# A change to a kernel

A Trainium2 kernel in Tile for eight cores. Each change is traced through the code before it is run; then its result is given, and at the end why.

## The inputs

From the reference program:

~~~python
kernel_name = 'mk_prb_d1_jaxref_r4_faa65b'
~~~

The reference program's inputs, by name, type and shape, before any split over the cores:

~~~text
L0_attn_x: bfloat16 [16, 512, 256]
L0_attn_Wq: bfloat16 [512, 256]
L0_attn_Wkv_down: bfloat16 [64, 256]
L0_attn_Wk_up: bfloat16 [512, 64]
L0_attn_Wv_up: bfloat16 [512, 64]
L0_attn_Wo: bfloat16 [256, 512]
L0_ffn_w_gate: bfloat16 [704, 256]
L0_ffn_w_up: bfloat16 [704, 256]
L0_ffn_w_down: bfloat16 [256, 704]
~~~

## The kernel

This version passes the check below.

~~~python
import concourse.bass as bass
from concourse import mybir
from concourse.kernels.custom_comms.mesh import tile_mesh_allgather_device
from concourse.libnrt import PhysicalAddress, get_dma_mask_from_physical, logical_to_physical_core_id
F32 = mybir.dt.float32
F16 = mybir.dt.float16
BF = mybir.dt.bfloat16
I32 = mybir.dt.int32
U16 = mybir.dt.uint16
A = mybir.AluOpType
AF = mybir.ActivationFunctionType
X = mybir.AxisListType.X
ALL = ("core_a", "core_b", "hbm")
GROUPS = [list(range(8))]
NT = 8
NH = 16
P1 = 3
ET = mybir.EngineType
MANUAL = {ET.PE, ET.DVE, ET.Activation, ET.SP}
NORM_ON_ACT = range(8)
def input_shard_spec():
    return {
        "L0_attn_x": (ALL, None, None),
        "L0_ffn_w_gate": (("core_a", "core_b"), "hbm"),
        "L0_ffn_w_up": (("core_a", "core_b"), "hbm"),
        "L0_ffn_w_down": (ALL, None),
    }
def gather_on_rank0(tc, cc, recv, out, mine):
    for arm in tc.SwitchCoreId([mybir.EngineType.Pool]):
        me = arm.logical % 8
        phys = [logical_to_physical_core_id(arm.logical - me + r, arm.node_id_4, trn_type="TRN2") for r in range(8)]
        masks = [get_dma_mask_from_physical(p, phys[0]) for p in phys]
        to = PhysicalAddress.from_phys(phys[0])
        cc.remote_dma(out[:, me], mine, remote_sem=recv, pid=to.pnc, routing_id=to.rid, dma_engine_mask=masks[me])
        if me == 0:
            cc.wait_inc(recv, sum(m.bit_count() for m in masks), acquire=[out])
def v16(ap):
    return ap.rearrange("p (b j) -> p b j", j=16)
def ajb(ap):
    return ap.rearrange("p (a j b) -> p a j b", a=4, j=16)
def bc(ap):
    return ap.rearrange("p (a b) -> p a b", a=4)[:, :, None, :].to_broadcast([128, 4, 16, 11])
MAGIC = 1.5 * 2.0**22
S14 = 2.0**14
def fp4_round(nc, y):
    yu = y.bitcast(U16)
    nc.vector.tensor_scalar(yu, yu, 255, None, A.add)
    nc.vector.tensor_scalar(yu, yu, 0xFE00, None, A.bitwise_and)
def fp4_exponent(nc, y, e):
    nc.vector.tensor_scalar(e.bitcast(I32), y.bitcast(I32), 0x7F800000, None, A.bitwise_and)
    nc.vector.tensor_scalar(e, e, 1.0, MAGIC, A.max, A.mult)
def fp4_grid(nc, y, e, y3, out, scale_bc):
    nc.gpsimd.tensor_tensor(y, y, e, A.add)
    nc.gpsimd.tensor_tensor(y, y, e, A.subtract)
    return nc.gpsimd.tensor_tensor(out, y3, scale_bc, A.mult)
def kernel(tc, ins, outs):
    nc = tc.nc
    out = outs[0]
    x = ins["L0_attn_x"]
    with (
        tc.sbuf_pool(name="const", bufs=1) as cp,
        tc.sbuf_pool(name="work", bufs=2) as wp,
        tc.sbuf_pool(name="pexp", bufs=3) as ep,
        tc.psum_pool(name="psA", bufs=2) as pA,
        tc.psum_pool(name="psB", bufs=3) as pB,
        tc.psum_pool(name="psC", bufs=3) as pC,
        tc.manual_schedule(engines=MANUAL),
    ):
        due, clock = [], [0]
        def later(n, f, *a):
            due.append((clock[0] + n, f, a))
        def tick():
            now = [d for d in due if d[0] <= clock[0]]
            due[:] = [d for d in due if d[0] > clock[0]]
            for _, f, a in now:
                f(*a)
            clock[0] += 1
        warm = cp.tile([128, 512], BF, name="warm")
        nc.vector.memset(warm[:], 0.0)
        neg = cp.tile([1, 512], F16, name="neg")
        nc.vector.memset(neg[:], -1.0)
        LT = [cp.tile([128, 1024], F16, name=f"LT{i}") for i in range(2)]
        QA = [cp.tile([128, 8, 512], F16, name=f"QA{i}") for i in range(2)]
        LR = [slice(0, 64), slice(64, 128)]
        ZR = [slice(64, 128), slice(0, 64)]
        OR = [slice(64, 65), slice(0, 1)]
        wz = warm[:].bitcast(F16)
        for i, eng in enumerate((nc.vector, nc.gpsimd)):
            eng.memset(LT[i][ZR[i], :], 0.0)
            eng.memset(QA[i][ZR[i], 0:1, :], 0.0)
        def neg_rows():
            for i in range(2):
                nc.sync.dma_start(
                    out=LT[i][OR[i], :].rearrange("p (a n) -> p a n", a=2),
                    in_=neg[:, None, :].to_broadcast([1, 2, 512]),
                )
        def zero_qa(g, n):
            for i in range(2):
                nc.sync.dma_start(out=QA[i][ZR[i], g : g + n, :], in_=wz[ZR[i], None, :].to_broadcast([64, n, 512]))
        xb = cp.tile([128, NT, 256], BF, name="xb")
        xf = x[:, :, :].rearrange("b (t p) d -> p (b t) d", p=128)
        nc.sync.dma_start(out=xb[:, 0:2, :], in_=xf[:, 0:2, :])
        nc.scalar.dma_start(out=xb[:, 2:4, :], in_=xf[:, 2:4, :])
        wkv = cp.tile([64, 256], BF, name="wkv")
        nc.scalar.dma_start(out=wkv[:], in_=ins["L0_attn_Wkv_down"][:, :])
        wk = cp.tile([128, 4, 64], BF, name="wk")
        nc.scalar.dma_start(out=wk[:], in_=ins["L0_attn_Wk_up"][:, :].rearrange("(k p) m -> p k m", p=128))
        wq = cp.tile([128, 4, 256], BF, name="wq")
        nc.scalar.dma_start(out=wq[:], in_=ins["L0_attn_Wq"][:, :].rearrange("(k p) m -> p k m", p=128))
        for i in range(2, 4):
            nc.sync.dma_start(out=xb[:, 2 * i : 2 * i + 2, :], in_=xf[:, 2 * i : 2 * i + 2, :])
        wgu = cp.tile([88, 4, 128], BF, name="wgu")
        nc.sync.dma_start(out=wgu[:, 0:2, :], in_=ins["L0_ffn_w_gate"][:, :].rearrange("(h p) c -> p h c", p=88))
        nc.sync.dma_start(out=wgu[:, 2:4, :], in_=ins["L0_ffn_w_up"][:, :].rearrange("(h p) c -> p h c", p=88))
        wd = cp.tile([32, 704], BF, name="wd")
        nc.sync.dma_start(out=wd[:], in_=ins["L0_ffn_w_down"][:, :])
        neg_rows()
        zero_qa(1, 3)
        wv = cp.tile([128, 4, 64], BF, name="wv")
        nc.sync.dma_start(out=wv[:], in_=ins["L0_attn_Wv_up"][:, :].rearrange("(k p) m -> p k m", p=128))
        wo = cp.tile([128, 2, 512], BF, name="wo")
        nc.sync.dma_start(out=wo[:], in_=ins["L0_attn_Wo"][:, :].rearrange("(k p) m -> p k m", p=128))
        zero_qa(4, 4)
        mhalf = cp.tile([128, 4], F32, name="mhalf")
        nc.vector.memset(mhalf[:], -0.5)
        idf = cp.tile([128, 128], F32, name="idf")
        nc.gpsimd.memset(idf[:], 0.0)
        nc.gpsimd.affine_select(
            out=idf[:], in_=idf[:], compare_op=A.not_equal, fill=1.0, base=0,
            pattern=[[-1, 128]], channel_multiplier=1,
        )
        idh = cp.tile([128, 128], F16, name="idh")
        idb = cp.tile([128, 128], BF, name="idb")
        dummy = cp.tile([128, 4], F32, name="dummy")
        nc.scalar.activation(dummy[:], mhalf[:], AF.Exp)
        Ln = cp.tile([128, NT, 65], F16, name="Ln")
        nc.gpsimd.memset(Ln[:, :, 64:65], 1.0)
        def warm_up(n):
            for _ in range(n):
                pwm = pB.tile([128, 512], F32, name="pwm", tag="B")
                nc.tensor.matmul(pwm[:], warm[:, 0:128], warm[:], start=True, stop=True)
        st = cp.tile([128, NT, 6], F32, name="st")
        mv = cp.tile([128, NT, 2], F32, name="mv")
        rstd = cp.tile([128, NT], F32, name="rstd")
        nmean = cp.tile([128, NT], F32, name="nmean")
        xn = cp.tile([128, NT, 256], F16, name="xn")
        xn32 = cp.tile([128, NT, 256], F32, name="xn32")
        xnT = cp.tile([128, 2, 1024], F16, name="xnT")
        def ln_stats(t0):
            for t in range(t0, t0 + 4):
                nc.vector.bn_stats(st[:, t, :], xb[:, t, :])
                if t > t0:
                    nc.vector.bn_aggr(mv[:, t - 1, :], st[:, t - 1, :])
            nc.vector.bn_aggr(mv[:, t0 + 3, :], st[:, t0 + 3, :])
        def ln_rstd(hb):
            sl = slice(4 * hb, 4 * hb + 4)
            nc.vector.tensor_scalar(rstd[:, sl], mv[:, sl, 1], 1e-5, None, A.add)
            nc.gpsimd.tensor_tensor(rstd[:, sl], rstd[:, sl], mhalf[:], A.pow)
        def ln_xn(t):
            nc.vector.tensor_scalar(xn[:, t, :], xb[:, t, :], mv[:, t, 0:1], rstd[:, t : t + 1], A.subtract, A.mult)
        def ln_nmean(hb):
            sl = slice(4 * hb, 4 * hb + 4)
            nc.vector.scalar_tensor_tensor(nmean[:, sl], mv[:, sl, 0], -1.0, rstd[:, sl], A.mult, A.mult)
        def xn_transpose(hb):
            ts = range(4 * hb, 4 * hb + 4)
            for k in range(2):
                pt = pC.tile([128, 4, 128], F16, name="pt", tag="C")
                for t in ts:
                    nc.tensor.transpose(pt[:, t - 4 * hb, :], xn[:, t, k * 128 : k * 128 + 128], idh[:])
                nc.scalar.copy(xnT[:, k, hb * 512 : hb * 512 + 512], pt[:].rearrange("p a b -> p (a b)"))
        wkvT = cp.tile([128, 2, 128], F16, name="wkvT")
        Mw = cp.tile([128, 2, 4, 128], F16, name="Mw")
        def weights_qk():
            pw = pC.tile([128, 2, 64], BF, name="pw", tag="C")
            for k in range(2):
                nc.tensor.transpose(pw[:, k, :], wkv[:, k * 128 : k * 128 + 128], idb[0:64, 0:64])
            nc.scalar.copy(wkvT[:, :, 0:64], pw[:])
            nc.scalar.copy(wkvT[:, :, 64:128], pw[:])
            for par in range(2):
                pm = pA.tile([128, 2, 4, 64], F32, name="pm", tag="A")
                for mt in range(2):
                    for pr in range(4):
                        nc.tensor.matmul(
                            pm[:, mt, pr, :],
                            wq[64 * par : 64 * par + 64, pr, mt * 128 : mt * 128 + 128],
                            wk[64 * par : 64 * par + 64, pr, :],
                            start=True, stop=True,
                        )
                nc.scalar.mul(Mw[:, :, :, 64 * par : 64 * par + 64], pm[:], 0.125)
        def latents(b):
            tk = slice(b * 512, b * 512 + 512)
            pl = pA.tile([128, 512], F32, name="pl", tag="A")
            for k in range(2):
                nc.tensor.matmul(pl[:], wkvT[:, k, :], xnT[:, k, tk], start=(k == 0), stop=(k == 1))
            nc.vector.tensor_copy(LT[0][0:64, tk], pl[0:64, :])
            return lambda: nc.scalar.copy(LT[1][64:128, tk], pl[64:128, :])
        def latents_n(b):
            pn = pA.tile([128, 4, 64], F32, name="pn", tag="A")
            for t in range(4):
                for k in range(2):
                    nc.tensor.matmul(
                        pn[:, t, :], xnT[:, k, (4 * b + t) * 128 : (4 * b + t + 1) * 128], wkvT[:, k, 0:64],
                        start=(k == 0), stop=(k == 1),
                    )
            nc.scalar.copy(Ln[:, 4 * b : 4 * b + 4, 0:64], pn[:])
        def queries(g, between=None):
            b, pr = divmod(g, 4)
            pq = pC.tile([128, 512], F32, name="pq", tag="C")
            for k in range(2):
                nc.tensor.matmul(
                    pq[:], Mw[:, k, pr, :], xnT[:, k, b * 512 : b * 512 + 512], start=(k == 0), stop=(k == 1)
                )
            nc.scalar.copy(QA[0][0:64, g, :], pq[0:64, :])
            if between:
                between()
            nc.scalar.copy(QA[1][64:128, g, :], pq[64:128, :])
        wguq = cp.tile([88, 4, 128], F16, name="wguq")
        wdq = cp.tile([32, 704], F16, name="wdq")
        wsend = cp.tile([128, 544], F16, name="wsend")
        wall = cp.tile([128, 8, 544], F16, name="wall")
        nc.gpsimd.memset(wsend[64:128, 512:544], 0.0)
        wspec = {
            "gu": (88, 32, wgu[:].rearrange("p a b -> p (a b)")),
            "d": (32, 44, wd[:]),
        }
        wst = {}
        for tag, (P, NB, _) in wspec.items():
            F = NB * 16
            wst[tag] = [
                cp.tile([P, n], d, name=f"w{i}_{tag}") for i, (n, d) in enumerate(((NB, F32), (NB, F32), (F, F16)))
            ]
        def wq_scale(tag):
            P, NB, w = wspec[tag]
            nc.vector.tensor_reduce(wst[tag][0][:], v16(w), X, A.max, apply_absolute_value=True)
        def wq_inv(tag):
            P, NB, w = wspec[tag]
            am, iv, y = wst[tag]
            nc.vector.tensor_scalar(am[:], am[:], S14 / 6.0, 1e-12 * S14, A.mult, A.max)
            nc.vector.reciprocal(iv[:], am[:])
            nc.gpsimd.tensor_tensor(v16(y[:]), v16(w), iv[:, :, None].to_broadcast([P, NB, 16]), A.mult)
        def wq_round(tag):
            am, _, y = wst[tag]
            fp4_round(nc, y[:])
            if tag == "gu":
                nc.gpsimd.tensor_tensor(
                    v16(wguq[:].rearrange("p a b -> p (a b)")), v16(y[:]),
                    am[:, :, None].to_broadcast([88, 32, 16]), A.mult,
                )
            else:
                nc.vector.tensor_tensor(
                    wdq[:].rearrange("p (a j b) -> p a b j", a=4, j=16),
                    y[:].rearrange("p (a b j) -> p a b j", a=4, j=16),
                    am[:].rearrange("p (a b) -> p a b", a=4)[:, :, :, None].to_broadcast([32, 4, 11, 16]), A.mult,
                )
        def send_gu():
            pg = pC.tile([128, 4, 88], F16, name="pg", tag="C")
            for i in range(4):
                nc.tensor.transpose(pg[:, i, :], wguq[:, i, :], idh[0:88, 0:88])
            nc.vector.tensor_copy(
                wsend[:, 0:352].rearrange("p (m j b) -> p m j b", m=2, j=16),
                pg[:].rearrange("p a b -> p (a b)").rearrange("p (m b j) -> p m j b", m=2, j=16),
            )
        def send_d():
            pd = pC.tile([128, 6, 32], F16, name="pd", tag="C")
            for c in range(6):
                n = 128 if c < 5 else 64
                nc.tensor.transpose(pd[0:n, c, :], wdq[:, c * 128 : c * 128 + n], idh[0:32, 0:32])
            ds = wsend[:, 352:544].rearrange("p (c o) -> p c o", c=6)
            nc.vector.tensor_copy(ds[:, 0:5, :], pd[:, 0:5, :])
            nc.vector.tensor_copy(ds[0:64, 5, :], pd[0:64, 5, :])
            later(1, send_all)
        def send_all():
            tile_mesh_allgather_device(tc, wall[:], wsend[:], "R p f -> S p R f", replica_groups=GROUPS)
        wak = wall[:].rearrange("p (a k) n -> p a k n", k=2)
        def w_up(m, k, hf):
            return wak[:, 2 * hf : 2 * hf + 2, k, 176 * m : 176 * m + 176]
        def w_down(c):
            return wall[:, :, 352 + 32 * c : 384 + 32 * c]
        woT = cp.tile([128, 4, 256], BF, name="woT")
        BT = cp.tile([128, 4, 256], F16, name="BT")
        def weights_vo(step):
            if step == 0:
                pwo = pC.tile([128, 4, 256], BF, name="pwo", tag="C")
                for dt_ in range(4):
                    for ot in range(2):
                        nc.tensor.transpose(
                            pwo[:, dt_, ot * 128 : ot * 128 + 128], wo[:, ot, dt_ * 128 : dt_ * 128 + 128], idb[:]
                        )
                nc.scalar.copy(woT[:], pwo[:])
                return
            half = step - 1
            pb = pC.tile([128, 2, 256], F32, name="pb", tag="C")
            for par in range(2):
                ps = slice(64 * par, 64 * par + 64)
                for i in range(2):
                    pr = 2 * half + i
                    nc.tensor.matmul(pb[ps, i, :], wv[ps, pr, :], woT[ps, pr, :], start=True, stop=True)
            nc.scalar.copy(BT[:, 2 * half : 2 * half + 2, :], pb[:])
        xq = cp.tile([128, NT, 256], F16, name="xq")
        xqT = cp.tile([128, 2, 1024], F16, name="xqT")
        def normal_x(t2):
            for t in (t2, t2 + 1):
                nc.scalar.activation(
                    xn32[:, t, :], xb[:, t, :], AF.Identity, bias=nmean[:, t : t + 1], scale=rstd[:, t : t + 1]
                )
        quant_ops = {}
        fl = "p t (b j) -> p (t b) j"
        qx = {}
        def qx_am(t2):
            am = wp.tile([128, 32], F32, name="am_x", bufs=4)
            nc.vector.tensor_reduce(
                am[:], xn32[:, t2 : t2 + 2, :].rearrange(fl, j=16), X, A.max, apply_absolute_value=True
            )
            qx[t2] = am
        def qx_y(t2):
            am = qx[t2]
            nc.vector.tensor_scalar(am[:], am[:], 1.0 / 6.0, 1e-12, A.mult, A.max)
            iv = wp.tile([128, 32], F32, name="iv_x", bufs=4)
            nc.vector.reciprocal(iv[:], am[:])
            y = wp.tile([128, 512], F32, name="y_x", bufs=4)
            nc.gpsimd.tensor_tensor(
                v16(y[:]), xn32[:, t2 : t2 + 2, :].rearrange(fl, j=16), iv[:, :, None].to_broadcast([128, 32, 16]),
                A.mult,
            )
            qx[t2] = am, y
        def qx_e(t2):
            am, y = qx[t2]
            e = wp.tile([128, 512], F32, name="e_x", bufs=3)
            fp4_exponent(nc, y[:], e[:])
            quant_ops[t2] = fp4_grid(
                nc, y[:], e[:], v16(y[:]), xq[:, t2 : t2 + 2, :].rearrange(fl, j=16),
                am[:, :, None].to_broadcast([128, 32, 16]),
            )
        def xq_transpose(t2):
            px = pC.tile([128, 2, 2, 128], F16, name="px", tag="C")
            for i in range(2):
                for k in range(2):
                    nc.tensor.transpose(px[:, k, i, :], xq[:, t2 + i, k * 128 : k * 128 + 128], idh[:])
            nc.scalar.copy(xqT[:, :, t2 * 128 : t2 * 128 + 256], px[:].rearrange("p k t c -> p k (t c)"))
        On = cp.tile([128, NT, 512], F16, name="On")
        OT = cp.tile([128, 4, 1024], F16, name="OT")
        mcs, PTs, pos_ = {}, {}, {}
        def head(h):
            g, par = divmod(h, 2)
            return g, par, g // 4, g % 4
        def s_max(h, qt):
            g, par, b, pr = head(h)
            if par == 0 and qt == 0:
                mcs[g] = wp.tile([128, 2, 4], F16, name="mc", bufs=3)
            ps = pB.tile([128, 512], F32, name="ps", tag="B")
            nc.tensor.matmul(
                ps[:], QA[par][:, g, qt:512:4], LT[par][:, b * 512 : b * 512 + 512], start=True, stop=True
            )
            return g, par, qt, ps
        def s_max_reduce(g, par, qt, ps):
            nc.vector.tensor_reduce(mcs[g][:, par, qt : qt + 1], ps[:], X, A.max)
            if qt == 3:
                nc.sync.dma_start(out=QA[par][OR[par], g, :], in_=mcs[g][:, par, :])
        def scores(h, kt):
            g, par, b, pr = head(h)
            if kt == 0:
                PTs[h] = ep.tile([128, 4, 512], F16, name="PT")
            sT = pA.tile([128, 512], F32, name="sT", tag="A")
            ks = slice((4 * b + kt) * 128, (4 * b + kt) * 128 + 128)
            nc.tensor.matmul(sT[:], LT[par][:, ks], QA[par][:, g, :], start=True, stop=True)
            nc.scalar.activation(PTs[h][:, kt, :], sT[:], AF.Exp)
        def av(h, qt):
            g, par, b, pr = head(h)
            if qt == 0:
                pos_[h] = pC.tile([128, 4, 65], F32, name="po", tag="C")
            for kt in range(4):
                nc.tensor.matmul(
                    pos_[h][:, qt, :], PTs[h][:, kt, qt * 128 : qt * 128 + 128], Ln[:, 4 * b + kt, :],
                    start=(kt == 0), stop=(kt == 3),
                )
            if qt == 3:
                rl = wp.tile([128, 4], F32, name="rl", bufs=4)
                nc.vector.reciprocal(rl[:], pos_[h][:, :, 64])
                later(1, norm, h, rl)
        def norm(h, rl):
            g, par, b, pr = head(h)
            po = pos_[h]
            hh = 2 * pr + par
            if h in NORM_ON_ACT:
                for q in range(4):
                    nc.scalar.mul(On[:, 4 * b + q, hh * 64 : hh * 64 + 64], po[:, q, 0:64], rl[:, q : q + 1])
            else:
                nc.vector.tensor_tensor(
                    On[:, 4 * b : 4 * b + 4, hh * 64 : hh * 64 + 64], po[:, :, 0:64],
                    rl[:, :, None].to_broadcast([128, 4, 64]), A.mult,
                )
            if h % 2 == 1:
                later(2, o_transpose, h // 2)
        def o_transpose(g):
            b, pr = divmod(g, 4)
            pot = pC.tile([128, 4, 128], F16, name="pot", tag="C")
            for qt in range(4):
                nc.tensor.transpose(pot[:, qt, :], On[:, 4 * b + qt, pr * 128 : pr * 128 + 128], idh[:])
            nc.scalar.copy(OT[:, pr, b * 512 : b * 512 + 512], pot[:].rearrange("p a b -> p (a b)"))
        def scores2(s, i):
            qh, h = s // 4, 12 + s % 4
            g, par, b, pr = head(h)
            if i == 0:
                PTs[NH + s] = ep.tile([128, 4, 256], F16, name="PT2")
            pool, tag = (pA, "A") if s < 2 or i == 0 else (pB, "B")
            sT = pool.tile([128, 2, 256], F32, name="sT2", tag=tag)
            for k in range(2):
                ks = slice((4 + 2 * i + k) * 128, (4 + 2 * i + k) * 128 + 128)
                nc.tensor.matmul(
                    sT[:, k, :], LT[par][:, ks], QA[par][:, g, 256 * qh : 256 * qh + 256], start=True, stop=True
                )
            nc.scalar.activation(PTs[NH + s][:, 2 * i : 2 * i + 2, :], sT[:], AF.Exp)
        def av2(s, i):
            if i == 0:
                pos_[NH + s] = pC.tile([128, 2, 65], F32, name="po2", tag="C")
            po = pos_[NH + s]
            for kt in range(4):
                nc.tensor.matmul(
                    po[:, i, :], PTs[NH + s][:, kt, i * 128 : i * 128 + 128], Ln[:, 4 + kt, :],
                    start=(kt == 0), stop=(kt == 3),
                )
            if i == 1:
                rl = wp.tile([128, 2], F32, name="rl2", bufs=4)
                nc.vector.reciprocal(rl[:], po[:, :, 64])
                later(1, norm2, s, rl)
        def norm2(s, rl):
            qh, hh_ = s // 4, 4 + s % 4
            po = pos_[NH + s]
            t0 = 4 + 2 * qh
            if s < 0:
                for q in range(2):
                    nc.scalar.mul(On[:, t0 + q, hh_ * 64 : hh_ * 64 + 64], po[:, q, 0:64], rl[:, q : q + 1])
            else:
                nc.vector.tensor_tensor(
                    On[:, t0 : t0 + 2, hh_ * 64 : hh_ * 64 + 64], po[:, :, 0:64],
                    rl[:, :, None].to_broadcast([128, 2, 64]), A.mult,
                )
            if s % 2 == 1:
                later(2, o_transpose2, 2 + s % 4 // 2, qh)
        def o_transpose2(pr, qh):
            t0 = 4 + 2 * qh
            pot = pC.tile([128, 2, 128], F16, name="pot2", tag="C")
            for q in range(2):
                nc.tensor.transpose(pot[:, q, :], On[:, t0 + q, pr * 128 : pr * 128 + 128], idh[:])
            nc.scalar.copy(OT[:, pr, t0 * 128 : t0 * 128 + 256], pot[:].rearrange("p a b -> p (a b)"))
        hh = cp.tile([128, NT, 704], F16, name="hh")
        mine = cp.tile([128, NT, 256], BF, name="mine")
        acc = cp.tile([128, 4, 256], F32, name="acc")
        hqT_s = {}
        hq_s = [cp.tile([128, 768], BF, name=f"hq{i}") for i in range(3)]
        for i in range(3):
            nc.gpsimd.memset(hq_s[i][:, 704:768], 0.0)
        def ffn_up(t, hf):
            pgu = []
            for m, pool, tag in ((0, pA, "A"), (1, pC, "C")):
                p2 = pool.tile([128, 2, 176], F32, name="p2" + tag, tag=tag)
                for k in range(2):
                    nc.tensor.matmul(
                        p2[:], xqT[:, k, t * 128 : t * 128 + 128], w_up(m, k, hf), start=(k == 0), stop=(k == 1)
                    )
                pgu.append(p2)
            sg = wp.tile([128, 2, 176], F32, name="sg", bufs=3)
            nc.scalar.activation(sg[:], pgu[0][:], AF.Silu)
            later(1, ffn_h, t, hf, sg, pgu)
        def ffn_h(t, hf, sg, pgu):
            nc.vector.scalar_tensor_tensor(
                hh[:, t, 352 * hf : 352 * hf + 352].rearrange("p (a n) -> p a n", a=2),
                sg[:], 2.0**-7, pgu[1][:], A.mult, A.mult,
            )
        def ffn_quant(t):
            hm = wp.tile([128, 44], F32, name="hm", bufs=5)
            nc.vector.tensor_reduce(
                hm[:], hh[:, t, :].rearrange("p (a j b) -> p a b j", a=4, j=16), X, A.max, apply_absolute_value=True
            )
            later(1, ffn_quant1, t, hm)
        def ffn_quant1(t, hm):
            nc.vector.tensor_scalar(hm[:], hm[:], 2.0**21 / 6.0, 1e-12 * 2.0**14, A.mult, A.max)
            hi = wp.tile([128, 44], F32, name="hi", bufs=4)
            nc.vector.reciprocal(hi[:], hm[:])
            later(1, ffn_quant2, t, hm, hi)
        def ffn_quant2(t, hm, hi):
            hi16 = wp.tile([128, 44], F16, name="hi16", bufs=4)
            nc.vector.tensor_scalar(hi16[:], hi[:], 128.0, 60000.0, A.mult, A.min)
            yh = wp.tile([128, 704], F16, name="yh", bufs=3)
            nc.gpsimd.tensor_tensor(ajb(yh[:]), ajb(hh[:, t, :]), bc(hi16[:]), A.mult)
            later(2, ffn_quant3, t, hm, yh)
        def ffn_quant3(t, hm, yh):
            fp4_round(nc, yh[:])
            nc.gpsimd.tensor_tensor(ajb(hq_s[t % 3][:, 0:704]), ajb(yh[:]), bc(hm[:]), A.mult)
        def hq_transpose(t):
            pht = pC.tile([128, 6, 128], BF, name="pht", tag="C")
            for c in range(6):
                nc.tensor.transpose(pht[:, c, :], hq_s[t % 3][:, c * 128 : c * 128 + 128], idb[:])
            hqT = wp.tile([128, 6, 128], BF, name="hqT", bufs=4)
            if t < 4:
                nc.scalar.copy(hqT[:], pht[:])
            else:
                nc.vector.tensor_copy(hqT[:], pht[:])
            hqT_s[t] = hqT
        def ffn_down(t, prs):
            hqT = hqT_s.pop(t)
            pf = pC.tile([128, 256], F32, name="pf", tag="C")
            nc.tensor.matmul(pf[:], idb[:], xb[:, t, :], start=True, stop=False)
            for pr in prs:
                nc.tensor.matmul(pf[:], OT[:, pr, t * 128 : t * 128 + 128], BT[:, pr, :], start=False, stop=False)
            pf3 = pf[:].rearrange("p (r o) -> p r o", r=8)
            for c in range(6):
                nc.tensor.matmul(pf3, hqT[:, c, :], w_down(c), start=False, stop=(c == 5))
            if len(prs) == 4:
                nc.scalar.copy(mine[:, t, :], pf[:])
            else:
                nc.scalar.copy(acc[:, t - 4, :], pf[:])
        pf2s = {}
        def attn_out(t, prs):
            if prs[0] == 0:
                pf2s[t] = pB.tile([128, 256], F32, name="pf2", tag="B")
            pf = pf2s[t]
            for pr in prs:
                nc.tensor.matmul(
                    pf[:], OT[:, pr, t * 128 : t * 128 + 128], BT[:, pr, :], start=(pr == 0), stop=(pr == 3)
                )
            if prs[-1] == 3:
                nc.vector.tensor_tensor(mine[:, t, :], pf[:], acc[:, t - 4, :], A.add)
        of = out[:, :, :].rearrange("(r b) (t p) d -> p r b t d", r=8, p=128)
        CH = ((0, 2), (2, 2), (4, 2), (6, 1), (7, 1))
        evs = {t0: cp.tile([128, 8, n, 256], BF, name=f"every{t0}") for t0, n in CH}
        def clear_out():
            with tc.issue_after(quant_ops[6].ins):
                for e in evs.values():
                    nc.gpsimd.memset(e[:].bitcast(F32), 0.0)
        def send_out(i):
            t0, n = CH[i]
            gather_on_rank0(tc, cc, cc.sems[i], evs[t0][:], mine[:, t0 : t0 + n, :])
            if t0 < 6:
                later(6, store_out, i)
            else:
                store_out(i)
        def store_out(i):
            t0, n = CH[i]
            for t in range(n):
                nc.sync.dma_start(out=of[:, :, t0 // 4, t0 % 4 + t, :], in_=evs[t0][:, :, t, :])
        maxes = [(h, qt) for h in range(NH) for qt in range(4)]
        pend = []
        def next_max(n=1):
            for _ in range(n):
                if maxes:
                    pend.append(s_max(*maxes.pop(0)))
        def reduce_max(n=2):
            for _ in range(n):
                if pend:
                    s_max_reduce(*pend.pop(0))
        warm_up(9)
        nc.vector.tensor_copy(idb[:], idf[:])
        nc.vector.tensor_copy(idh[:], idf[:])
        weights_qk()
        warm_up(3)
        ln_stats(0)
        ln_rstd(0)
        wq_scale("gu")
        ln_nmean(0)
        normal_x(0)
        for t in range(4):
            ln_xn(t)
        xn_transpose(0)
        wq_inv("gu")
        qx_am(0)
        qx_y(0)
        lt1 = latents(0)
        queries(0, lt1)
        wq_round("gu")
        qx_e(0)
        next_max(3)
        normal_x(2)
        reduce_max(1)
        next_max(1)
        reduce_max(1)
        queries(1)
        next_max(1)
        reduce_max(2)
        next_max(2)
        wq_scale("d")
        wq_inv("d")
        send_gu()
        latents_n(0)
        qx_am(2)
        reduce_max(1)
        next_max(1)
        tick()
        qx_y(2)
        reduce_max(1)
        next_max(1)
        ln_stats(4)
        ln_rstd(1)
        tick()
        later(0, wq_round, "d")
        later(0, queries, 2)
        later(1, qx_e, 2)
        later(1, ln_nmean, 1)
        later(2, send_d)
        later(1, normal_x, 4)
        later(2, qx_am, 4)
        later(3, qx_y, 4)
        later(3, xq_transpose, 0)
        later(3, normal_x, 6)
        later(4, queries, 3)
        later(5, qx_am, 6)
        later(6, qx_e, 4)
        later(6, qx_y, 6)
        later(7, xq_transpose, 2)
        later(8, qx_e, 6)
        for t in range(4, 8):
            later(8 + (t - 4), ln_xn, t)
        later(11, xq_transpose, 4)
        later(13, xn_transpose, 1)
        later(15, xq_transpose, 6)
        later(17, lambda: latents(1)())
        later(19, latents_n, 1)
        later(20, queries, 4)
        for h in range(P1):
            for i in range(4):
                scores(h, i)
                reduce_max()
                if i == 3:
                    for qt in range(4):
                        later(2 + qt, av, h, qt)
                tick()
                next_max()
        later(4, clear_out)
        for t in range(NT):
            for hf in range(2):
                ffn_up(t, hf)
                reduce_max()
                tick()
                if (2 * t + hf) % 4 != 3:
                    next_max()
        for n in range(1, 4):
            later((0, 1, 6, 11)[n], queries, 4 + n)
        for n in range(3):
            later((14, 16, 18)[n], weights_vo, n)
        with tc.collective(replica_groups=GROUPS, shared_outs=[e[:] for e in evs.values()], sems=len(CH)) as cc:
            for i in range(NT):
                t = (i + 4) % 8
                q = 4 * i + 1
                later(q, ffn_quant, t)
                later(q + 8, hq_transpose, t)
                d = q + 11
                later(d, ffn_down, t, range(4 if t < 4 else 0))
                if t in (1, 3):
                    later(d + 1, send_out, t // 2)
            n0 = 4 * (8 - P1)
            later(n0 + 26, attn_out, 6, range(2))
            later(n0 + 27, attn_out, 7, range(2))
            later(n0 + 30, attn_out, 4, range(4))
            later(n0 + 31, attn_out, 5, range(4))
            later(n0 + 32, send_out, 2)
            for h in range(P1, 12):
                for i in range(4):
                    scores(h, i)
                    reduce_max()
                    if i == 3:
                        for qt in range(4):
                            later(2 + qt, av, h, qt)
                    tick()
                    next_max()
            for s in range(8):
                for i in range(2):
                    scores2(s, i)
                    reduce_max()
                    if i == 1:
                        for q in range(2):
                            later(2 + q, av2, s, q)
                    tick()
                    next_max()
            while due:
                tick()
            for t in (6, 7):
                attn_out(t, range(2, 4))
                send_out(t - 3)
~~~

## The check

Each version is built for the chip and then run in the instruction-level simulator with its race detector on. The run must end, and the outputs must be finite and agree with the reference within bounds. A version can fail by a data race, a semaphore race, a deadlock, NaN or inf, wrong values, a read of memory that it has not written, or a refusal by the build. The simulator fills memory that was never written with NaN and refuses most reads of bytes that still belong to an earlier tile. Tile gives a tile its slot at its first write; tiles of one tag take their slots in the order in which the code first writes them, while other ready work may be reordered; a deadlock over slots is found when the kernel is built. The race detector takes semaphore waits and drains, with what follows from them, as order. Queue order serves between TensorE's matmuls and transposes, except in the row-tile case below; on another engine it does not order a compute instruction's write after an earlier compute instruction's read, whatever the distance. It also counts as data races, when nothing orders them, two engines on one PSUM bank and 32-partition quadrant, reads included; two matmuls from different row tiles of one tiling mode into one bank and quadrant; and two Pool instructions in which different Q7 cores both read or both write the same 16 partitions, the cores being counted from each operand's start partition. A wait on an engine's compute instruction covers its earlier compute instructions. Most reads of SBUF or PSUM bytes last written under another tensor's name are refused, padding included.

## Change 1, to the kernel above

~~~diff
--- before.py
+++ after.py
@@ -452,7 +452,7 @@
             nc.gpsimd.memset(hq_s[i][:, 704:768], 0.0)
         def ffn_up(t, hf):
             pgu = []
-            for m, pool, tag in ((0, pA, "A"), (1, pC, "C")):
+            for m, pool, tag in ((0, pC, "C"), (1, pA, "A")):
                 p2 = pool.tile([128, 2, 176], F32, name="p2" + tag, tag=tag)
                 for k in range(2):
                     nc.tensor.matmul(
~~~

### Trace

1. The diff has one hunk, in `ffn_up`. The tuple becomes `((0, pC, "C"), (1, pA, "A"))`. The gate product (m=0) moves from pool pA (tag A, 2 slots) to pC (tag C, 3 slots). The up product (m=1) moves from pC to pA. Tile names become "p2C" for gate and "p2A" for up. The shape stays [128, 2, 176] F32, and no index or semaphore is named.

2. Operands. `p2` is 352 fp32 = 1408 bytes per partition, inside one 2 KiB bank whichever pool supplies it. The pools still come to 2+3+3 = 8 banks. `pgu` is still appended in the order m=0, m=1, so `pgu[0]` remains the gate read by `AF.Silu` and `pgu[1]` the up operand of `scalar_tensor_tensor`. That instruction has one PSUM tensor input (`sg` is SBUF), which the Trainium skill's PSUM page allows. Values are unchanged.

3. Accumulation. Each p2 is one group, `start=(k == 0), stop=(k == 1)`, alone in its own bank. The matmul with `start` clears whatever bits an earlier tenant left, so nothing stale is added.

4. Lifetimes. The gate tile is last read by Silu, emitted inside the same `ffn_up` call. The up tile is last read by `ffn_h`, queued through `later(1, ffn_h, ...)`. Tag C therefore holds its p2 for a shorter time than before, while tag A, with only 2 slots, now holds one across a tick. Question: does any other A tile get written while two up tiles are unread?

5. Clock. It starts at 0, and two `tick()` calls precede the `later(0, wq_round, "d")` block, so that block is queued at clock 2. `later(17, lambda: latents(1)())` is due at 19, `later(19, latents_n, 1)` at 21. The loop of P1=3 heads ticks 12 times, at clocks 2 to 13. The ffn loop starts at 14; trip j calls `ffn_up` at clock 14+j, then ticks.

6. First trips. j=0 at clock 14: up(0) takes an A slot, the last scores having been drained by Exp, and `ffn_h`(0) is due at 15. Tick 14 does not run it. j=1 at clock 15: up(1) takes the other slot; tick 15 emits `ffn_h`(0). j=2: up(2) reuses up(0)'s slot after `ffn_h`(0), which is emitted earlier on DVE. By themselves the ffn trips close with two slots.

7. Middle trip, j=5 (t=2, hf=1), clock 19. Up(4) was written at clock 18 with its `ffn_h` due at 19; up(5) has just been written. Both A slots are held. Tick 19 builds `now` in list order and `due` keeps insertion order. `latents(1)` was appended at clock 2, `ffn_h`(4) at clock 18, so `latents(1)` runs first.

8. `latents(1)` takes `pl` with `tag="A"`. Its first matmul needs up(4)'s slot, which is free only when `ffn_h`(4) has read it on DVE. Next, `nc.vector.tensor_copy(LT[0][0:64, tk], pl[0:64, :])` is emitted on DVE, which reads `pl`. `ffn_h`(4) is emitted on DVE after it.

9. Can DVE run `ffn_h`(4) ahead of the copy? `MANUAL` contains `ET.DVE` and `ET.PE`, passed to `tc.manual_schedule(engines=MANUAL)`, so these engines keep the written order; the Trainium skill also gives VectorE as a strict FIFO. The cycle is: copy waits for the `pl` matmul; that matmul waits for up(4)'s release; the release waits for `ffn_h`(4); `ffn_h`(4) stands behind the copy. Before the change the A tile was released by Silu, already emitted on ACT, so no such cycle existed.

10. Remaining places. At tick 21 `latents_n(1)` takes an A tile ahead of `ffn_h`(6), but its reader is `nc.scalar.copy` on ACT; PE merely waits on DVE there, and no loop appears from that alone. After the ffn loop, at clock 30, up(14) was drained at tick 29 and up(15) is drained at tick 30, between `scores(3, 0)` and `scores(3, 1)`, so these trips go through.

11. Weighing. Values, banks and operands hold. The cycle in steps 7 to 9 involves only fixed orders and two slots, so it is met on every schedule. The forecast is a slot deadlock, found as the kernel is built.

Verdict before the run: it deadlocks (chance of passing: 4 in 100).

### Result

The version deadlocked.

~~~text
concourse.bass_interp.DeadlockException: Deadlock detected!
Tile pl_717 (needed by I-718, InstMatmult from kernel.py::194) is waiting for a slot of tag 'A' of pool 'psA' (bufs=2); all of that tag's slots are held by p2A_688, p2A_711.
If the tiles on a line above must be live at the same time, raise bufs= for their tag or give some of them another tag.
Core 0, ins I-719, InstMatmult from kernel.py::194 deadlocked waiting for instruction I-718, InstMatmult from kernel.py::194 to start in instruction I-719
Core 0, ins I-720, InstTensorCopy from kernel.py::195 deadlocked waiting for instruction I-719, InstMatmult from kernel.py::194 to complete in instruction I-720
Core 0, ins I-721, InstTensorCopy from kernel.py::196 deadlocked waiting for instruction I-720, InstTensorCopy from kernel.py::195 to complete in instruction I-721
Core 0, ins I-721, InstTensorCopy from kernel.py::196 deadlocked waiting for instruction I-719, InstMatmult from kernel.py::194 to complete in instruction I-721
Core 0, ins I-722, InstTensorScalarPtr from kernel.py::466 deadlocked waiting for instruction I-720, InstTensorCopy from kernel.py::195 to start in instruction I-722
Core 0, ins I-723, InstActivation from kernel.py::386 deadlocked waiting for instruction I-721, InstTensorCopy from kernel.py::196 to start in instruction I-723
Core 0, ins I-724, InstActivation from kernel.py::386 deadlocked waiting for instruction I-723, InstActivation from kernel.py::386 to start in instruction I-724
Core 0, ins I-725, InstActivation from kernel.py::386 deadlocked waiting for instruction I-723, InstActivation from kernel.py::386 to start in instruction I-725
Core 0, ins I-726, InstActivation from kernel.py::386 deadlocked waiting for instruction I-724, Ins
~~~

## Trying a fix

Steps 7 to 9 found this: pl_717 wants the slot of p2A_688, I-720 is its DVE copy, and I-722, the reader of p2A_688, stands behind that copy; p2A_711 holds the other slot. One repair is to emit each up tile's ffn_h before the next tick's latents(1).

~~~diff
--- before.py
+++ after.py
@@ -462,5 +462,5 @@
             sg = wp.tile([128, 2, 176], F32, name="sg", bufs=3)
             nc.scalar.activation(sg[:], pgu[0][:], AF.Silu)
-            later(1, ffn_h, t, hf, sg, pgu)
+            later(0, ffn_h, t, hf, sg, pgu)
         def ffn_h(t, hf, sg, pgu):
             nc.vector.scalar_tensor_tensor(
~~~

At tick 19, ffn_h(4) is already on DVE and only up(5) lacks a written reader, so pl has a slot; at tick 21 pn likewise finds only up(7) unread. Silu precedes each ffn_h in the code, so no backward wait appears. Tag C holds its tiles no longer than before the change. Banks and values stay the same. The remaining risk is an ordering conflict from the earlier DVE reads, which looks small. Chance of passing: 93 in 100.

The patched version passed the check.

The run confirms that reading each up tile one tick earlier lets the build order everything and keeps the values; it passed in the simulator and was not run on a chip. The patch cures the fault for the check and keeps the whole pool swap. It gives up the tick between `Silu` and `ffn_h`, in which VectorE had other work queued ahead of that wait. No other place needs mending.

## Why change 1 failed

The rule that decides the case is that a tile's slot stays taken until its last reader has run, so on engines kept in written order that reader must not stand behind work that waits for the slot. It comes from the message together with the code. Before the change the A tile was the gate, whose reader, the `Silu`, was already issued within `ffn_up`; the up tile waited a tick in tag C, which has three slots.

On a chip. The build stops while the instructions are being ordered, so no program exists and nothing reaches a chip.

The trace in hindsight. Steps 7 to 9 decided it, and they hold. That the written order is kept rested on `MANUAL` and `manual_schedule`, whose body is not printed; the message bears it out. Step 10's places, `latents_n(1)` at tick 21 and the end of the ffn loop, were not reached in the failing run. The patched version passes through both, with `ffn_h` one tick earlier, so they are not tested as the trace describes them. No second fault showed.

To carry over. When a change swaps the pool tags of tiles whose readers run at different times, find who takes that tag's next slot before the later reader is issued, and check whether that tenant's own reader, or other work that waits for the tenant, stands ahead of the later reader on an engine kept in written order.
